# A change to a kernel

A Trainium2 kernel in raw Bass. Each change is traced through the code before it is run; then its result is given, and at the end why.

## The inputs

From the reference program:

~~~python
kernel_name = 'mk_gnn_resnorm_d2_gnn_r8_f3c02a'
~~~

The reference program's inputs, by name, type and shape:

~~~text
x: float32 [1250, 768]
src: int32 [40000]
dst: int32 [40000]
edge_type_3: int32 [40000]
node_type_3: int32 [1250]
L0_gnn_W_fc: float32 [64, 64]
L0_gnn_attn_l: float32 [12, 64]
L0_gnn_attn_r: float32 [12, 64]
L0_gnn_W_res: float32 [64, 64]
L1_gnn_node_emb: float32 [3, 128]
L1_gnn_w_rel1: float32 [3, 896, 896]
L1_gnn_w_root1: float32 [896, 896]
L1_gnn_b1: float32 [896]
L1_gnn_w_rel2: float32 [3, 896, 768]
L1_gnn_w_root2: float32 [896, 768]
L1_gnn_b2: float32 [768]
L1_gnn_w_rel3: float32 [3, 768, 768]
L1_gnn_w_root3: float32 [768, 768]
L1_gnn_b3: float32 [768]
~~~

## The kernel

This version passes the check below. Parts that the changes do not touch are left out, as marked.

~~~python
import itertools
from contextlib import ExitStack
import concourse.bass as bass
from concourse import mybir
ALU = mybir.AluOpType
ACT = mybir.ActivationFunctionType
AX = mybir.AxisListType
F32 = mybir.dt.float32
F32R = mybir.dt.float32r
BF16 = mybir.dt.bfloat16
FP16 = mybir.dt.float16
I32 = mybir.dt.int32
U16 = mybir.dt.uint16
N = 1250
T = 125
NT = N // T
E = 40000
CH = 125
NCH = E // CH
CG = 4
REM_R = 4
LANES = 128
NRUN = NCH // CG
EQ = 4
EJ = NCH // EQ
R = 3
WD = 25
NW = N // WD
WT = T // WD
KEY = R * WD
BANK = NT // 2
MAGIC = 12582912.0
EXACT = 4096.0
WITHIN = "the kernel's own arithmetic keeps 0 <= lo < hi <= NRUN: hi = max(last + 1, 1), lo <= hi - 1"
H = 12
HH = H // 2
HD = 64
D = H * HD
KX = D // 128
D1 = D + 128
SLOPE = 0.2
# ... lines 42 to 48 stand in the diff
        sem = lambda name: ctx.enter_context(nc.semaphore(name))
        with (nc.sbuf_tensor("edges_raw", [EJ, 3, EQ, CH], I32) as raw,
              nc.sbuf_tensor("edges_tile", [EJ, EQ, CH], F32) as stile,
              nc.sbuf_tensor("edges_key", [EJ, EQ, CH], F32) as key,
              nc.sbuf_tensor("edges_rem", [EJ, EQ, CH], F32) as rem):
            flt = raw[:].bitcast(F32)
        oh_key = sb("oh_key", [CH, 2, CG, NT * KEY], BF16)
        sb("edges_rounding", [CH, 16], F32)
        ends = sb("chunk_ends", [EJ, 2, EQ], F32)
# ... lines 58 to 68 stand in the diff
        tabf = sb("table_f", [1, NW], F32)
# ... lines 70 to 77 stand in the diff
        attn = sb("attn", [2 * H, HD], F32)
# ... lines 79 to 87 stand in the diff
        raw_in = sem("raw_in"); conv = sem("conv"); keyed = sem("keyed"); turned = sem("turned")
        edges_ready = sem("edges_ready"); ends_ready = sem("ends_ready"); ends_out = sem("ends_out")
        row_in = sem("row_in"); rem_ready = sem("rem_ready"); consts = sem("consts"); dv = sem("dv")
        rng_ready = sem("rng_ready")
        tab_in = sem("tab_in"); tab_ready = sem("tab_ready")
# ... lines 93 to 97 left out
        half = sem("csum_half"); summed = sem("summed"); turned_c = sem("turned_c"); tp_free = sem("tp_free")
        magic = sem("magic"); csum_kept = sem("csum_kept")
        w_in = sem("w_in"); cleared = sem("cleared"); small_turned = sem("small_turned")
        small_kept = sem("small_kept"); u_sum = sem("u_sum"); u_ready = sem("u_ready"); x_in = sem("x_in")
        xt_turned = sem("xt_turned"); xt_kept = sem("xt_kept"); proj_done = sem("proj_done")
        proj_kept = sem("proj_kept"); proj_out = sem("proj_out")
# ... lines 104 to 113 left out
        def _(sp):
            for n, name in enumerate(("src", "dst", "edge_type_3")):
                sp.dma_start(raw[:, n], io[name].rearrange("(q j p) -> j q p", q=EQ, j=EJ)).then_inc(raw_in, 16)
            for b in range(2):
                sp.dma_start(wfc2[:, b], io["L0_gnn_W_fc"]).then_inc(w_in, 16)
                sp.dma_start(wres2[:, b], io["L0_gnn_W_res"]).then_inc(w_in, 16)
            sp.dma_start(attn[0:H, :], io["L0_gnn_attn_l"]).then_inc(w_in, 16)
            sp.dma_start(attn[H:2 * H, :], io["L0_gnn_attn_r"]).then_inc(w_in, 16)
            sp.dma_start(xs[:], io["x"][0:T, :]).then_inc(x_in, 16)
            sp.wait_ge(ends_ready, 2)
            with nc.allow_non_contiguous_dma(reason="640 numbers"):
                sp.dma_start(dram["ends"].rearrange("m (q j) -> j m q", q=EQ), ends[:]).then_inc(ends_out, 16)
# ... lines 126 to 153 left out
        def _(pool):
            counted = dict(allow_small_or_imprecise_dtypes=True)
# ... lines 156 to 168 left out
        def _(dve):
# ... lines 170 to 194 left out
            for b in range(2):
                q = slice(b * HD, (b + 1) * HD)
                uq = u[q].rearrange("p k c -> p (k c)")
                for m in range(2):
                    at = m * H + b
# ... lines 200 to 240 left out
            items = [dve.alloc_register(f"items_dve{p}") for p in range(2)]
            for p in range(2):
                dve.reg_mov(items[p], 0)
            def one_hots(tt, i):
                w, p = tt * (2 * WT) + i, i % 2
                with dve.Fori(*run_range(dve, w)) as q:
                    n = dve.snap(items[p])
                    for b in range(CG):
                        dve.wait_ge(oh_used[p][b], n)
                        c = q * CG + b
                        nc.vector.tensor_scalar(oh_key[:, p, b], iota_key[:].rearrange("e s r d -> e (s r d)"),
                                                edge[:, 1, bass.ds(c, 1)], minus_w[:, bass.ds(w, 1)],
                                                ALU.subtract, ALU.is_equal).then_inc(oh_ready[p][b], 1)
                    dve.reg_add(items[p], items[p], 1)
            def add_counts(tt, b):
# ... lines 256 to 259 left out
                nc.vector.tensor_tensor(csf[:], stage[0:T, b, 0], stage[0:T, b, 1], ALU.add).then_inc(half, 1)
                dve.wait_ge(half, g + 1)
                nc.vector.tensor_tensor(csf[:], csf[:], stage[0:T, b, 2], ALU.add).then_inc(summed, 1)
# ... lines 263 to 274 left out
        def _(act):
            act.wait_ge(consts, 10)
            def keep_turned(g):
                act.wait_ge(xt_turned, g + 1)
                act.wait_ge(proj_done, g)
                nc.scalar.copy(xT[:], tp[:, 0:2, 0:KX // 2 * T].rearrange("p m (k n) -> p m k n", n=T)).then_inc(xt_kept, 1)
            def keep_products(g):
                act.wait_ge(proj_done, g + 1)
# ... lines 283 to 291 stand in the diff
                if not (isinstance(g, int) and g == 0):
                    act.wait_ge(summed, g - 1)
                for i in range(WT):
                    w = b * WT + i
                    act.wait_ge(win_full[w % 2], tt * WT + w // 2 + 1)
                    for m in range(2):
                        nc.scalar.copy(
                            stage[:, b, :, m * BANK:(m + 1) * BANK, i * WD:(i + 1) * WD],
                            win[0:T + 1, w % 2, m, 0:BANK * KEY].rearrange("p (s r d) -> p r s d", s=BANK, r=R)
# ... lines 301 to 305 left out
            def no_edges(tt, b):
                g = tt * 2 + b
                act.wait_ge(summed, g + 1)
                nc.scalar.copy(csum[:, :, bass.ds(g * T, T)], csf[:]).then_inc(csum_kept, 1)
                act.wait_ge(turned_c, g + 1)
                for m, k in enumerate((4, 4, 2)):
                    nc.scalar.activation(nbr[:, bass.ds(g, 1), m * 4 * T:(m * 4 + k) * T],
                                         tp[0:T, m:m + 1, 0:k * T], ACT.Relu, scale=-NOEDGE,
                                         bias=nob[:]).then_inc(tp_free, 1)
# ... lines 315 to 324 left out
        def _(pe):
            pe.wait_ge(keyed, 2)
            for m, ed in enumerate((rem[:], key[:])):
                for q in range(EQ):
                    ins = nc.tensor.transpose(tp[0:CH, m, q * EJ:(q + 1) * EJ], ed[:, q], ident[0:EJ, 0:EJ])
                ins.then_inc(turned, 1)
# ... lines 331 to 341 left out
            items = [pe.alloc_register(f"items_pe{p}") for p in range(2)]
# ... lines 343 to 347 left out
            def window(tt, w):
# ... lines 349 to 354 left out
                with pe.Fori(lo, hi) as q:
                    n = pe.snap(items[p])
                    for b in range(CG):
                        pe.wait_ge(oh_ready[p][b], n + 1)
                        for m in range(2):
                            ins = nc.tensor.matmul(win[:, p, m, 0:BANK * KEY], oh_rem[:, bass.ds(q, 1), :, b].rearrange("e q s -> e (q s)"),
                                                   oh_key[:, p, b, m * BANK * KEY:(m + 1) * BANK * KEY],
                                                   start=False, stop=False, skip_group_check=True)
                        ins.then_inc(oh_used[p][b], 1)
                    pe.reg_add(items[p], items[p], 1)
                zeros_onto(p, 1, False).then_inc(win_full[p], 1)
            def turn_x(g):
                pe.wait_ge(x_in, g * 16 + 16)
                pe.wait_ge(proj_kept, g * 5)
                if not (isinstance(g, int) and g == 0):
                    pe.wait_ge(tp_free, g * 3 - 3)
                for k in range(KX):
                    ins = nc.tensor.transpose(tp[:, k // 3, (k % 3) * T:(k % 3 + 1) * T],
                                              xs[:, k * 128:(k + 1) * 128], ident[0:T, 0:T])
                ins.then_inc(xt_turned, 1)
            def residual(g):
                pe.wait_ge(xt_kept, g + 1)
                for k in range(KX):
                    nc.tensor.matmul(tp[0:T, k // 3, (k % 3) * 128:(k % 3 + 1) * 128], xT[:, k // 3, k % 3],
                                     wresT[:], start=True, stop=True)
            def scores(g):
# ... lines 381 to 387 stand in the diff
                g = tt * 2 + b
                pe.wait_ge(summed, g + 1)
                pe.wait_ge(proj_kept, (g + (1 if last else 2)) * 5)
                pe.wait_ge(tp_free, g * 3)
                for s in range(NT):
                    ins = nc.tensor.transpose(tp[0:T, s // 4, (s % 4) * T:(s % 4 + 1) * T], csf[:, s],
                                              ident[0:T, 0:T])
                ins.then_inc(turned_c, 1)
# ... lines 396 to 413 left out
def identity(nc, ident):
    with nc.semaphore("id_zero") as id_zero, nc.semaphore("id_done") as id_done, nc.Block() as block:
        @block.gpsimd
        def _(pool):
            nc.gpsimd.memset(ident[:], 0.0).then_inc(id_zero, 1)
            pool.wait_ge(id_zero, 1)
            nc.gpsimd.affine_select(out=ident[:], in_=ident[:], compare_op=ALU.not_equal, fill=1.0, base=0,
# ... lines 421 to 477 stand in the diff
        @block.sync
        def _(sp):
            def load_x(h):
                if h >= 2:
# ... lines 482 to 509 stand in the diff
            sp.dma_start(res, dram["res"].rearrange("(t p) f -> p t f", p=T)).then_inc(res_in, 16)
            sp.wait_ge(inv_ready, 1)
# ... lines 512 to 609 stand in the diff
                if u >= 2:
# ... lines 611 to 641 stand in the diff
                dve.wait_ge(denned, 2 * h + 1)
# ... lines 643 to 689 stand in the diff
                if s == 0:
                    pe.wait_ge(x_in[h % 2], 16 * (h // 2 + 1))
# ... lines 692 to 729 stand in the diff
TY = 64 + R
WS = 3
PA = 7
CHUNKS = [(o + sum((w + 3 - i) // 4 for i in range(j)), (w + 3 - j) // 4) for o, w in ROWS for j in range(4)]
# ... lines 734 to 742 left out
STEPS = []
# ... lines 744 to 763 left out
LAST = STEPS[-1]
# ... lines 765 to 769 left out
def halves_of_chunk(i):
# ... lines 771 to 773 left out
    at = i - next(x.i for x in STEPS if x.n == 2 and x.g == s.g) - 2
    return ((s.g - 1) * 4 + at // 5, at % 5) if 0 <= at < 20 else None
def rgcn_layers(nc, io, dram, out, ident, accT, back, emb_w, g_hi, g_lo, gs, bias, hot, hot_rows, emb_cols, many,
# ... lines 777 to 779 left out
    with ExitStack() as ctx:
        sem = lambda name: ctx.enter_context(nc.semaphore(name))
        sb = lambda name, shape: ctx.enter_context(nc.sbuf_tensor(name, shape, F32))
        pb = ctx.enter_context(nc.psum_tensor("banks", [128, 8, 512], F32))
# ... lines 784 to 869 left out
        def _(pe):
            def aggregate(s, exact):
# ... lines 872 to 884 left out
                for j, (a, b) in enumerate(pairs):
                    if not exact:
                        a, b = f32(a), f32(b)
                    ins = nc.tensor.matmul(pb[0:rows, PA, 0:s.w], a, b, start=j == 0, stop=j == len(pairs) - 1)
# ... lines 889 to 1094 left out
        def _(dve):
# ... lines 1096 to 1125 left out
            def embed(q):
                half = D1 // 2
                dve.wait_ge(emb_hi, q + 1)
                at = emb_w[32:32 + R, q].rearrange("p (c n) -> p c n", c=2)
                nc.vector.tensor_tensor(at, pb[32:32 + R, 2 * q:2 * q + 2, 0:half], f32(at), ALU.subtract).then_inc(emb_lo, 1)
            def split_w(s):
# ... lines 1132 to 1134 left out
                at = (slice(None), s.wi % WS, slice(0, s.mt * 128))
                nc.vector.tensor_tensor(w_lo[at], w_raw[:, s.wi % 2, 0:s.mt * 128], f32(w_hi[at]), ALU.subtract).then_inc(w_lo_done, 1)
            def scale(s):
# ... lines 1138 to 1146 left out
            def split_g(s):
# ... lines 1148 to 1150 left out
                if s.typed:
                    at = g_hi[64:TY, s.gi % 2, 0:s.w]
# ... lines 1153 to 1157 left out
            def low_turned(n, t):
                kt = STEPS[HEADS_OF[n]].kt
                for c in range(2):
                    w = (min(kt, 4 * c + 4) - 4 * c) * 128
                    dve.wait_ge(h_hi_done, H_READY[n - 1] + 2 * t + c + 1)
                    at = (slice(None), t, slice(c * 512, c * 512 + w))
# ... lines 1164 to 1169 left out
            def last_norm(c, stage):
                b, w, at = c % 4, CHUNKS[c][1], c // 4 * 7
# ... lines 1172 to 1186 left out
                else:
# ... lines 1188 to 1190 left out
                    nc.vector.tensor_scalar(tile, tile, mv_b[0:w, b, 0:1], ve_b[0:w, b, 2:3],
                                            ALU.subtract, ALU.mult).then_inc(tail_normed, 1)
# ... lines 1193 to 1204 left out
            for s in STEPS:
# ... lines 1206 to 1218 left out
                if layer is not None:
                    low_turned(s.n, 2 * layer + 1)
# ... lines 1221 to 1224 left out
            for c in range(8, 12):
                for stage in range(3):
                    last_norm(c, stage)
                if c > 8:
                    last_norm(c - 1, 3)
            last_norm(11, 3)
# ... lines 1231 to 1275 stand in the diff
def kernel(**inputs):
    import numpy as np
    import concourse.bacc as bacc
    from concourse.bass_utils import run_bass_kernel_spmd
    nc = bacc.Bacc("TRN2", target_bir_lowering=False, num_devices=1)
    arrays = {f"in_{n}_dram": np.ascontiguousarray(inputs[n]) for n in _INS}
    io = {n: nc.dram_tensor(f"in_{n}_dram", arrays[f"in_{n}_dram"].shape,
                            mybir.dt.from_np(arrays[f"in_{n}_dram"].dtype), kind="ExternalInput").ap() for n in _INS}
    out = nc.dram_tensor("out_0_dram", (N, D), F32, kind="ExternalOutput").ap()
    build(nc, io, out)
    return run_bass_kernel_spmd(nc, [arrays], core_ids=[0]).results[0]["out_0_dram"]
~~~

## The check

Each version is built for the chip and then run in the instruction-level simulator with its race detector on. The run must end, and the outputs must be finite and agree with the reference within bounds. A version can fail by a data race, a semaphore race, a deadlock, NaN or inf, wrong values, a read of memory that it has not written, or a refusal by the build. The simulator fills memory that was never written with NaN and refuses most reads of bytes that still belong to an earlier tile.

## Change 1, to the kernel above

~~~diff
--- before.py
+++ after.py
@@ -42,7 +42,8 @@
 EPS = 1e-5
 NOEDGE = 1e30
 ROWS = [(0, 418), (418, 416), (834, 416)]
-def count_matrices(nc, io, dram, csum, nbr, a1_high, a1_low, a2_col, a_rows, ident):
+def count_matrices(nc, io, dram, csum, nbr, a1_high, a1_low, a2_col, a_rows, under, ident):
+    stage, csf, xs, xT, res, iota_key, row, rowp, num = under
     with ExitStack() as ctx:
         sb = lambda name, shape, dt: ctx.enter_context(nc.sbuf_tensor(name, shape, dt))
         ps = lambda name, shape, dt: ctx.enter_context(nc.psum_tensor(name, shape, dt))
@@ -58,11 +59,7 @@
         edge = sb("edge_cols", [CH, 2, NCH], F32)
         iota_rem = sb("iota_rem", [CH, T, CG], FP16)
         rem16 = sb("rem_16", [CH, NCH], FP16)
-        iota_key = sb("iota_key", [CH, NT, R, WD], U16)
         minus_w = sb("minus_window", [CH, NW], F32)
-        row = sb("ends_row", [NW, 2, NCH], F32)
-        rowp = sb("ends_run", [NW, 2, NRUN], F32)
-        num = sb("run_numbers", [NW, 2, NRUN], F32)
         wst = sb("window_start", [NW, 2], F32)
         hit = sb("hits", [NW, 3, NRUN], F32)
         rng = sb("ranges", [NW, 4], F32)
@@ -70,8 +67,6 @@
         tab = sb("table", [1, NW], I32)
         oh_rem = sb("oh_rem", [CH, NRUN, LANES, CG], BF16)
         zero = sb("zero_a", [CH, LANES], BF16)
-        stage = sb("ct_stage", [T + 1, 2, R, NT, T], F32)
-        csf = sb("csum_f", [T, NT, T], F32)
         nob = sb("noedge_bias", [T, 1], F32)
         wfc2 = sb("wfc2", [HD, 2, HD], F32)
         wres2 = sb("wres2", [HD, 2, HD], F32)
@@ -79,9 +74,6 @@
         attnT = sb("attnT", [HD, 2 * H], F32)
         u = sb("u", [128, KX, 2 * H], F32)
         wresT = sb("wresT", [128, 128], F32)
-        xs = sb("x_tile", [T, D], F32)
-        xT = sb("xT_tile", [128, 2, KX // 2, T], F32)
-        res = sb("res_tile", [T, 2, D // 2], F32)
         win = ps("win", [LANES, 2, 2, 512], F32)
         tp = ps("tp", [128, 3, 512], F32)
         sc = ps("scores", [128, 2, 256], F32)
@@ -283,9 +275,9 @@
                 act.wait_ge(proj_out, g * 16)
                 nc.scalar.copy(res[:], tp[0:T, 0:2, 0:D // 2]).then_inc(proj_kept, 1)
                 nc.scalar.mul(a1_high[:, bass.ds(g, 1), :], sc[0:T, 0:1, 0:H], 1.0 - SLOPE).then_inc(proj_kept, 1)
-                nc.scalar.mul(a1_low[:, bass.ds(g, 1), :], sc[0:T, 0:1, 0:H], SLOPE).then_inc(proj_kept, 1)
+                nc.scalar.mul(a1_low[:, bass.ds(g, 1), :], sc[0:T, 0:1, 0:H], -SLOPE).then_inc(proj_kept, 1)
                 nc.scalar.copy(a2_col[:, bass.ds(g, 1), :], sc[0:T, 0:1, H:2 * H]).then_inc(proj_kept, 1)
-                nc.scalar.copy(a_rows[:, bass.ds(g * T, T)], sc[0:2 * H, 1, 0:T]).then_inc(proj_kept, 1)
+                nc.scalar.copy(a_rows[0:H, bass.ds(g * T, T)], sc[0:H, 1, 0:T]).then_inc(proj_kept, 1)
             def tile(tt, b):
                 g = tt * 2 + b
                 act.wait_ge(stored[b], tt * (16 * (R + 1)))
@@ -381,7 +373,7 @@
                 for k in range(KX):
                     nc.tensor.matmul(sc[0:T, 0, 0:2 * H], xT[:, k // 3, k % 3], u[:, k], start=k == 0, stop=k == KX - 1)
                 for k in range(KX):
-                    ins = nc.tensor.matmul(sc[0:2 * H, 1, 0:T], u[:, k], xT[:, k // 3, k % 3],
+                    ins = nc.tensor.matmul(sc[0:H, 1, 0:T], u[:, k, 0:H], xT[:, k // 3, k % 3],
                                            start=k == 0, stop=k == KX - 1)
                 ins.then_inc(proj_done, 1)
             def turn_sum(tt, b, last=False):
@@ -421,57 +413,60 @@
                                     pattern=[[-1, 128]], channel_multiplier=1).then_inc(id_done, 1)
 NU = H * NT
 YS = 5
-LEAD = 4
 GONE = 1e25
+MAXIMA = [(), (), (0,), (1,), (2,), (3,), (4, 5), (6,), (7,), (8, 9)]
 SPANS = [(0, 512), (512, 512), (1024, N - 1024)]
-def attention(nc, io, dram, x, res, cols, csum, nbr, node, ident):
+R1_SPANS = [(286, 512), (798, N - 798), (0, 286)]
+def attention(nc, io, dram, x, res, share, oT, cols, csum, csum16, nbr, y, node, ident):
     a1_high, a1_low, a2_col, a_rows = cols
+    row_of = lambda h: 32 + 32 * (h % 2)
     hot, hot_rows, emb_cols, many = node
     with ExitStack() as ctx:
         sb = lambda name, shape, dt: ctx.enter_context(nc.sbuf_tensor(name, shape, dt))
         ps = lambda name, shape, dt: ctx.enter_context(nc.psum_tensor(name, shape, dt))
         sem = lambda name: ctx.enter_context(nc.semaphore(name))
-        y = sb("y", [T, YS, N], F32)
         pw = sb("pw", [T, 3, N], F32)
-        a2b = sb("a2_spread", [T, 2, N], F32)
         lowb = sb("low_spread", [T, 2, N], F32)
         junk = sb("junk", [T, 2, N], BF16)
-        oT = sb("oT", [HD + 1, N], F32)
-        share = sb("share", [T, 2, NT // 2, HD], F32)
         wfc = sb("wfc", [HD, HD], F32)
         wfcT = sb("wfcT", [HD + 1, HD + 1], F32)
         tops = sb("tops", [T, NU], F32)
-        steps = sb("bias_steps", [T, 3, NT], F32)
-        low = sb("low_cols", [T, 2, NT], F32)
-        row = sb("low_rows", [NT, T], F32)
+        steps = sb("bias_steps", [T, 6, NT], F32)
+        lows_of = sb("low_cols", [T, 2, 2, NT], F32)
+        row = sb("low_rows", [2 * NT, T], F32)
         den = sb("den", [T, 2, NT // 2], F32)
         rden = sb("rden", [T, 2, NT // 2], F32)
         nt = sb("nt", [T, NT], I32)
         ntf = sb("ntf", [T, NT], F32)
-        kind = pw[:, 1, 0:NT * 96].rearrange("p (t k) -> p t k", t=NT)
+        over = nbr.rearrange("p t n -> p (t n)").bitcast(F32)
+        kind = over[:, 0:NT * 96].rearrange("p (t k) -> p t k", t=NT)
+        kinds_at = over[0:64, NT * 96:NT * 96 + N]
         kind_col = sb("kind_col", [64, 1], F32)
-        kinds_at = pw[0:64, 0]
-        emb = share[0:R].rearrange("p m t f -> p (m t f)")[:, 0:128]
+        emb = lowb[0:R, 0, 0:128]
         part = pw[0:NT * R, 2].rearrange("q (s d) -> q s d", s=NT)
         deg = sb("deg", [NT * R, T], F32)
         top_col = sb("top_col", [NT * R, 1], F32)
         top = sb("top", [1, 1], F32)
-        a1 = ps("a1_spread", [T, 3 * 512], F32)
-        po = ps("head_sums", [HD + 1, 3 * 512], F32)
-        pf = ps("head_out", [128, 2, 512], F32)
-        pd = pf[:, 0]
-        sums = pf[0:T, :, 0:NT // 2 * (HD + 1)].rearrange("p m (t f) -> p m t f", f=HD + 1)
-        turned_low = pf[0:NT, 1, 384:384 + T]
-        small_in = sem("small_in"); wfc_in = sem("wfc_in"); x_in = [sem(f"x_in{b}") for b in range(2)]
-        res_in = sem("res_in"); a2_out = sem("a2_out"); a2_in = [sem(f"a2_in{b}") for b in range(2)]
+        spreads = ps("spreads", [128, 5 * 512], F32)
+        a1, r1 = spreads[0:T, 0:N], spreads[0:T, N:2 * N]
+        pc = ps("head_sums", [128, 3 * 512], F32)
+        po = pc[0:HD + 1]
+        pd = pc[:, 0:512]
+        turned_low = pc[0:2 * NT, N:N + T]
+        turned_emb = spreads[:, 384:384 + R]
+        sums = spreads[0:T, 0:1024].rearrange("p (m c) -> p m c", m=2)[:, :, 0:NT // 2 * (HD + 1)].rearrange(
+            "p m (t f) -> p m t f", f=HD + 1)
+        small_in = sem("small_in"); deg_in = sem("deg_in"); emb_turned = sem("emb_turned"); emb_kept = sem("emb_kept"); wfc_in = sem("wfc_in"); x_in = [sem(f"x_in{b}") for b in range(2)]
+        res_in = sem("res_in")
         low_out = sem("low_out"); low_in = [sem(f"low_in{b}") for b in range(2)]
+        r1_in = [sem(f"r1_in{b}") for b in range(2)]; r1_set = sem("r1_set"); widened = sem("widened"); zed = sem("zed")
         kinds = sem("kinds"); ones = sem("x_ones"); a1_set = sem("a1_set")
         wfc_kept = sem("wfc_kept"); wfc_clear = sem("wfc_clear")
         dc = sem("dv_c0"); inv_ready = sem("inv_ready"); inv_out = sem("inv_out"); deg_turned = sem("deg_turned")
         most_in = sem("most_in"); nodes_read = sem("nodes_read")
         maxed = sem("maxed"); bias_step = sem("bias_step"); low_ready = sem("low_ready"); low_turned = sem("low_turned")
         low_kept = sem("low_kept")
-        risen = sem("risen"); bent = sem("bent"); raised = sem("raised"); weighed = sem("weighed"); summed = sem("summed_e")
+        bent = sem("bent"); raised = sem("raised"); weighed = sem("weighed"); summed = sem("summed_e")
         o_kept = sem("o_kept"); o_turned = sem("o_turned"); denned = sem("denned"); shared = sem("shared")
         res_added = sem("res_added")
         block = ctx.enter_context(nc.Block())
@@ -482,28 +477,21 @@
                     sp.wait_ge(x_in[h % 2], 16 * (h // 2))
                 sp.dma_start(x[:, :, h, 0:HD], io["x"][:, h * HD:(h + 1) * HD].rearrange("(t p) f -> p t f", p=T)
                              ).then_inc(x_in[h % 2], 16)
-            def load_a2(h):
-                if h >= 2:
-                    sp.wait_ge(risen, (h - 1) * NT)
-                sp.dma_start(a2b[:, h % 2], dram["a2"][h:h + 1, :].to_broadcast([T, N])).then_inc(a2_in[h % 2], 16)
             def spread_low(h):
                 sp.wait_ge(low_kept, h + 1)
-                sp.dma_start(dram["low"][h].rearrange("(t p) -> t p", p=T), row[:]).then_inc(low_out, 16)
+                sp.dma_start(dram["low"][h].rearrange("m (t p) -> (m t) p", p=T), row[:]).then_inc(low_out, 16)
                 sp.wait_ge(low_out, 16 * (h + 1))
                 if h >= 2:
-                    sp.wait_ge(bent, (h - 1) * NT)
-                sp.dma_start(lowb[:, h % 2], dram["low"][h:h + 1, :].to_broadcast([T, N])).then_inc(low_in[h % 2], 16)
-            sp.dma_start(dram["a2"], a_rows[H:2 * H, :]).then_inc(a2_out, 16)
+                    sp.wait_ge(r1_set, h - 1)
+                sp.dma_start(a_rows[row_of(h):row_of(h) + 1, :], dram["low"][h, 0:1]).then_inc(r1_in[h % 2], 16)
+                if h >= 2:
+                    sp.wait_ge(zed, (h - 1) * NT)
+                sp.dma_start(lowb[:, h % 2], dram["low"][h, 1:2].to_broadcast([T, N])).then_inc(low_in[h % 2], 16)
             sp.dma_start(wfc[:], io["L0_gnn_W_fc"]).then_inc(wfc_in, 16)
-            sp.wait_ge(a2_out, 16)
-            load_a2(0)
             load_x(0)
+            sp.dma_start(part, dram["deg"].rearrange("t (r s d) -> (t r) s d", r=R, s=NT)).then_inc(deg_in, 16)
             with nc.allow_non_contiguous_dma(reason="1250 numbers"):
                 sp.dma_start(nt[:], io["node_type_3"].rearrange("(t p) -> p t", p=T)).then_inc(small_in, 16)
-            sp.dma_start(emb, io["L1_gnn_node_emb"]).then_inc(small_in, 16)
-            sp.dma_start(kinds_at.bitcast(I32), io["node_type_3"].rearrange("(a n) -> a n", a=1).to_broadcast([64, N])).then_inc(small_in, 16)
-            sp.dma_start(part, dram["deg"].rearrange("t (r s d) -> (t r) s d", r=R, s=NT)).then_inc(small_in, 16)
-            load_a2(1)
             load_x(1)
             spread_low(0)
             spread_low(1)
@@ -512,98 +500,141 @@
             for t in range(NT):
                 sp.dma_start(dram["inv"][:, t * T:(t + 1) * T], deg[t * R:(t + 1) * R, :]).then_inc(inv_out, 16)
             for h in range(2, H):
-                load_a2(h)
                 load_x(h)
                 spread_low(h)
+            sp.wait_ge(maxed, NU)
+            sp.dma_start(kinds_at.bitcast(I32), io["node_type_3"].rearrange("(a n) -> a n", a=1).to_broadcast([64, N])).then_inc(small_in, 16)
+            sp.wait_ge(zed, (H - 1) * NT)
+            sp.dma_start(emb, io["L1_gnn_node_emb"]).then_inc(small_in, 16)
             sp.wait_ge(inv_out, 16 * NT)
             sp.wait_ge(res_in, 16)
         @block.gpsimd
         def _(pool):
             counted = dict(allow_small_or_imprecise_dtypes=True)
-            nc.gpsimd.iota(kind.rearrange("p t (c k) -> p t c k", c=3), [[0, NT], [0, 3], [1, 32]], channel_multiplier=0, **counted).then_inc(kinds, 1)
-            for b in range(2):
-                pool.wait_ge(kinds, b + 1)
-                nc.gpsimd.iota(kind_col[b * 32:(b + 1) * 32], [[0, 1]], channel_multiplier=1, **counted).then_inc(kinds, 1)
-            pool.wait_ge(kinds, 3)
-            nc.gpsimd.memset(emb_cols[:], 0.0).then_inc(kinds, 1)
-            pool.wait_ge(kinds, 4)
-            nc.gpsimd.memset(hot_rows[64:TY].bitcast(F32), 0.0).then_inc(kinds, 1)
-            pool.wait_ge(kinds, 5)
             nc.gpsimd.memset(wfcT[:], 0.0).then_inc(wfc_clear, 1)
             pool.wait_ge(wfc_clear, 1)
             nc.gpsimd.memset(x[:, :, :, HD:HD + 1], 1.0).then_inc(ones, 1)
             pool.wait_ge(ones, 1)
-            def bend(u):
-                h, s = divmod(u, NT)
-                pool.wait_ge(risen, u + 1)
-                if s == 0:
-                    pool.wait_ge(low_in[h % 2], 16 * (h // 2 + 1))
-                nc.gpsimd.tensor_tensor(y[:, u % YS], y[:, u % YS], lowb[:, h % 2], ALU.add).then_inc(bent, 1)
+            def lows(h):
+                a2, at, n = a2_col[:, :, h], [steps[:, j] for j in range(6)], h * 7
+                pool.wait_ge(maxed, (h + 1) * NT)
+                pool.wait_ge(low_ready, 2 * h)
+                nc.gpsimd.tensor_tensor(at[0], tops[:, h * NT:(h + 1) * NT], a2, ALU.add).then_inc(bias_step, 1)
+                nc.gpsimd.tensor_scalar(at[5], a2, SLOPE, None, ALU.mult).then_inc(bias_step, 1)
+                pool.wait_ge(bias_step, n + 1)
+                nc.gpsimd.tensor_scalar(at[1], at[0], 0.0, 1.0 - SLOPE, ALU.max, ALU.mult).then_inc(bias_step, 1)
+                nc.gpsimd.tensor_scalar(at[2], at[0], SLOPE, None, ALU.mult).then_inc(bias_step, 1)
+                pool.wait_ge(bias_step, n + 4)
+                nc.gpsimd.tensor_tensor(at[3], at[1], at[2], ALU.add).then_inc(bias_step, 1)
+                nc.gpsimd.tensor_scalar(at[4], at[0], -GONE, None, ALU.is_gt).then_inc(bias_step, 1)
+                pool.wait_ge(bias_step, n + 6)
+                nc.gpsimd.tensor_tensor(at[3], at[3], at[4], ALU.mult).then_inc(bias_step, 1)
+                pool.wait_ge(bias_step, n + 7)
+                if h >= 2:
+                    pool.wait_ge(low_turned, h - 1)
+                nc.gpsimd.tensor_tensor(lows_of[:, h % 2, 0], a2, at[3], ALU.subtract).then_inc(low_ready, 1)
+                nc.gpsimd.tensor_tensor(lows_of[:, h % 2, 1], at[5], at[3], ALU.subtract).then_inc(low_ready, 1)
+            def weights(u):
+                pool.wait_ge(raised, u + 1)
+                if u == 0:
+                    pool.wait_ge(nodes_read, 2)
+                if u >= 3:
+                    pool.wait_ge(summed, u - 2)
+                nc.gpsimd.tensor_tensor(pw[:, u % 3], y[:, u % YS], csum[:, u % NT], ALU.mult).then_inc(weighed, 1)
             def add(h):
                 pool.wait_ge(shared, h + 1)
                 if h == 0:
                     pool.wait_ge(res_in, 16)
                 at = res[:, :, h * HD:(h + 1) * HD]
-                nc.gpsimd.tensor_tensor(at, share[:].rearrange("p m t f -> p (m t) f"), at, ALU.add).then_inc(res_added, 1)
+                nc.gpsimd.tensor_tensor(at, share.rearrange("p m t f -> p (m t) f"), at, ALU.add).then_inc(res_added, 1)
+            def kinds_and_zeros():
+                pool.wait_ge(maxed, NU)
+                nc.gpsimd.iota(kind.rearrange("p t (c k) -> p t c k", c=3), [[0, NT], [0, 3], [1, 32]], channel_multiplier=0, **counted).then_inc(kinds, 1)
+                for b in range(2):
+                    pool.wait_ge(kinds, b + 1)
+                    nc.gpsimd.iota(kind_col[b * 32:(b + 1) * 32], [[0, 1]], channel_multiplier=1, **counted).then_inc(kinds, 1)
+                pool.wait_ge(kinds, 3)
+                nc.gpsimd.memset(emb_cols[:], 0.0).then_inc(kinds, 1)
+                pool.wait_ge(kinds, 4)
+                nc.gpsimd.memset(hot_rows[64:TY].bitcast(F32), 0.0).then_inc(kinds, 1)
+                pool.wait_ge(kinds, 5)
+            lows(0)
+            lows(1)
             for u in range(NU):
                 h, s = divmod(u, NT)
-                bend(u)
-                if s == 7 and h:
-                    add(h - 1)
+                weights(u)
+                if s == NT - 1 and h + 2 < H:
+                    lows(h + 2)
+                if s == 3 and h >= 2:
+                    add(h - 2)
+                if s == 5 and h == H - 2:
+                    kinds_and_zeros()
+            add(H - 2)
             add(H - 1)
         @block.scalar
         def _(act):
-            def lift(u):
+            def bend(u):
                 h, s = divmod(u, NT)
-                if s == 0:
-                    act.wait_ge(a2_in[h % 2], 16 * (h // 2 + 1))
-                if u >= YS:
-                    act.wait_ge(weighed, u - YS + 1)
-                nc.scalar.activation(y[:, u % YS], a2b[:, h % 2], ACT.Relu, scale=1.0 - SLOPE,
-                                     bias=a1_high[:, s, h:h + 1]).then_inc(risen, 1)
+                act.wait_ge(zed, u + 1)
+                nc.scalar.activation(y[:, u % YS], y[:, u % YS], ACT.Relu, scale=-1.0,
+                                     bias=a1_low[:, s, h:h + 1]).then_inc(bent, 1)
             def exponent(u):
-                h, s = divmod(u, NT)
                 act.wait_ge(bent, u + 1)
-                nc.scalar.activation(y[:, u % YS], y[:, u % YS], ACT.Exp, bias=a1_low[:, s, h:h + 1]).then_inc(raised, 1)
+                nc.scalar.activation(y[:, u % YS], y[:, u % YS], ACT.Exp, scale=-1.0).then_inc(raised, 1)
+            def keep_low(h):
+                act.wait_ge(low_turned, h + 1)
+                act.wait_ge(low_out, 16 * h)
+                nc.scalar.copy(row[:], turned_low).then_inc(low_kept, 1)
             def keep_sums(h):
                 act.wait_ge(summed, (h + 1) * NT)
+                act.wait_ge(low_turned, min(h + 3, H))
                 act.wait_ge(o_turned, h)
-                nc.scalar.copy(oT[:], po[:, 0:N]).then_inc(o_kept, 1)
-            for u in range(LEAD):
-                lift(u)
+                nc.scalar.copy(oT, po[:, 0:N].rearrange("p (t n) -> p t n", t=NT)).then_inc(o_kept, 1)
+            for t in range(NT):
+                nc.scalar.copy(csum[:, t], csum16[:, t]).then_inc(widened, 1)
+            keep_low(0)
+            keep_low(1)
+            bend(0)
             for u in range(NU):
                 h, s = divmod(u, NT)
+                if u + 1 < NU:
+                    bend(u + 1)
                 exponent(u)
-                if s == 1 and h:
+                if s == 2 and h:
                     keep_sums(h - 1)
-                if u + LEAD < NU:
-                    lift(u + LEAD)
+                    if h + 1 < H:
+                        keep_low(h + 1)
             keep_sums(H - 1)
         @block.vector
         def _(dve):
-            def node_tables():
-                dve.wait_ge(small_in, 64)
-                dve.wait_ge(kinds, 5)
-                nc.vector.tensor_copy(ntf[:], nt[:]).then_inc(dc, 1)
-                nc.vector.tensor_copy(kinds_at, kinds_at.bitcast(I32)).then_inc(dc, 1)
+            def degrees():
+                dve.wait_ge(deg_in, 16)
                 nc.vector.tensor_reduce(deg[:], part.rearrange("q s d -> q d s"), AX.X, ALU.add).then_inc(dc, 1)
-                dve.wait_ge(dc, 3)
-                nc.vector.tensor_tensor(hot[:], kind[:, :, 0:TY],
-                                        ntf[:, :, None].to_broadcast([T, NT, TY]), ALU.is_equal)
-                nc.vector.tensor_scalar(hot_rows[0:64], kinds_at, kind_col[:], None, ALU.is_equal)
+                dve.wait_ge(dc, 1)
                 nc.vector.tensor_reduce(top_col[:], deg[:], AX.X, ALU.max).then_inc(most_in, 1)
                 nc.vector.tensor_scalar(deg[:], deg[:], 1.0, None, ALU.max).then_inc(dc, 1)
-                dve.wait_ge(dc, 4)
+                dve.wait_ge(dc, 2)
                 nc.vector.reciprocal(deg[:], deg[:]).then_inc(inv_ready, 1)
                 dve.wait_ge(deg_turned, 2)
-                for c in range(3):
-                    nc.vector.tensor_copy(emb_cols[:, c * 32:c * 32 + R], pd[:, 64:64 + R])
                 nc.vector.tensor_reduce(top[:], pd[0:1, 0:NT * R], AX.X, ALU.max).then_inc(nodes_read, 1)
                 dve.wait_ge(wfc_clear, 1)
                 nc.vector.tensor_copy(wfcT[0:HD, 0:HD], pd[0:HD, 128:128 + HD]).then_inc(wfc_kept, 1)
                 nc.vector.memset(wfcT[HD:HD + 1, HD:HD + 1], 1.0).then_inc(wfc_kept, 1)
                 dve.wait_ge(nodes_read, 1)
-                nc.vector.tensor_scalar(many[:], top[:], EXACT, None, ALU.is_gt)
+                nc.vector.tensor_scalar(many[:], top[:], EXACT, None, ALU.is_gt).then_inc(nodes_read, 1)
+            def kind_tables():
+                dve.wait_ge(small_in, 48)
+                dve.wait_ge(kinds, 5)
+                nc.vector.tensor_copy(ntf[:], nt[:]).then_inc(dc, 1)
+                nc.vector.tensor_copy(kinds_at, kinds_at.bitcast(I32)).then_inc(dc, 1)
+                dve.wait_ge(dc, 4)
+                nc.vector.tensor_tensor(hot[:], kind[:, :, 0:TY],
+                                        ntf[:, :, None].to_broadcast([T, NT, TY]), ALU.is_equal)
+                nc.vector.tensor_scalar(hot_rows[0:64], kinds_at, kind_col[:], None, ALU.is_equal)
+            def emb_columns():
+                dve.wait_ge(emb_turned, 1)
+                for c in range(3):
+                    nc.vector.tensor_copy(emb_cols[:, c * 32:c * 32 + R], turned_emb).then_inc(emb_kept, 1)
             def best(u):
                 h, t = divmod(u, NT)
                 dve.wait_ge(a1_set, h + 1)
@@ -611,31 +642,17 @@
                     dve.wait_ge(maxed, u - 1)
                 nc.vector.tensor_tensor_reduce(junk[:, u % 2], a1[:, 0:N], nbr[:, t], 1.0, -NOEDGE / 10,
                                                ALU.subtract, ALU.max, tops[:, u:u + 1]).then_inc(maxed, 1)
-            def lows(h):
-                a2, at = a2_col[:, :, h], [steps[:, n] for n in range(3)]
-                dve.wait_ge(maxed, (h + 1) * NT)
-                nc.vector.tensor_tensor(at[0], tops[:, h * NT:(h + 1) * NT], a2, ALU.add).then_inc(bias_step, 1)
-                dve.wait_ge(bias_step, h * 3 + 1)
-                nc.vector.scalar_tensor_tensor(out=at[1], in0=at[0], scalar=SLOPE, in1=at[0],
-                                               op0=ALU.mult, op1=ALU.max).then_inc(bias_step, 1)
-                dve.wait_ge(bias_step, h * 3 + 2)
-                nc.vector.scalar_tensor_tensor(out=at[2], in0=at[1], scalar=-GONE, in1=at[1],
-                                               op0=ALU.is_gt, op1=ALU.mult).then_inc(bias_step, 1)
-                dve.wait_ge(bias_step, h * 3 + 3)
-                if h >= 2:
-                    dve.wait_ge(low_turned, h - 1)
-                nc.vector.scalar_tensor_tensor(out=low[:, h % 2], in0=a2, scalar=SLOPE, in1=at[2],
-                                               op0=ALU.mult, op1=ALU.subtract).then_inc(low_ready, 1)
-            def keep_low(h):
-                dve.wait_ge(low_turned, h + 1)
-                dve.wait_ge(low_out, 16 * h)
-                nc.vector.tensor_copy(row[:], turned_low).then_inc(low_kept, 1)
-            def weights(u):
-                dve.wait_ge(raised, u + 1)
-                if u >= 3:
-                    dve.wait_ge(summed, u - 2)
-                nc.vector.scalar_tensor_tensor(out=pw[:, u % 3], in0=y[:, u % YS], scalar=1.0, in1=csum[:, u % NT],
-                                               op0=ALU.min, op1=ALU.mult).then_inc(weighed, 1)
+            def bend_low(u):
+                h, s = divmod(u, NT)
+                dve.wait_ge(r1_set, h + 1)
+                if s == 0:
+                    dve.wait_ge(low_in[h % 2], 16 * (h // 2 + 1))
+                if u == 0:
+                    dve.wait_ge(widened, NT)
+                if u >= YS:
+                    dve.wait_ge(weighed, u - YS + 1)
+                nc.vector.scalar_tensor_tensor(out=y[:, u % YS], in0=r1, scalar=a1_high[:, s, h:h + 1],
+                                               in1=lowb[:, h % 2], op0=ALU.add, op1=ALU.max).then_inc(zed, 1)
             def divide(h):
                 dve.wait_ge(o_turned, h + 1)
                 nc.vector.tensor_scalar(den[:], sums[:, :, :, HD], 1e-30, None, ALU.max).then_inc(denned, 1)
@@ -643,47 +660,52 @@
                 nc.vector.reciprocal(rden[:], den[:]).then_inc(denned, 1)
                 dve.wait_ge(denned, 2 * h + 2)
                 dve.wait_ge(res_added, h)
-                nc.vector.tensor_tensor(share[:], sums[:, :, :, 0:HD],
+                nc.vector.tensor_tensor(share, sums[:, :, :, 0:HD],
                                         rden[:, :, :, None].to_broadcast([T, 2, NT // 2, HD]), ALU.mult).then_inc(shared, 1)
             for t in range(NT):
                 best(t)
-            lows(0)
-            best(NT)
-            best(NT + 1)
-            keep_low(0)
-            node_tables()
-            for t in range(2, NT):
+            degrees()
+            for t in range(NT):
                 best(NT + t)
-            lows(1)
-            for u in range(NU):
-                h, s = divmod(u, NT)
-                more = h + 2 < H
-                if s == NT - 1 and more:
-                    best(u + 2 * NT)
-                weights(u)
-                if s == 0 and h + 1 < H:
-                    keep_low(h + 1)
-                if s < NT - 1 and more:
-                    best(u + 2 * NT)
-                if s == 3 and h:
-                    divide(h - 1)
-                if s == NT - 1 and more:
-                    lows(h + 2)
+            for h in range(H):
+                for s in range(NT):
+                    bend_low(h * NT + s)
+                    if h >= 2 and s == 1:
+                        divide(h - 2)
+                    if h + 2 < H:
+                        for t in MAXIMA[s]:
+                            best((h + 2) * NT + t)
+            kind_tables()
+            emb_columns()
+            divide(H - 2)
             divide(H - 1)
         @block.tensor
         def _(pe):
             def spread(h):
                 if h:
                     pe.wait_ge(maxed, h * NT)
-                for o, w in SPANS:
-                    ins = nc.tensor.matmul(a1[:, o:o + w], ident[0:H, h:h + 1].to_broadcast([H, T]), a_rows[0:H, o:o + w], start=True, stop=True)
+                for i, (o, w) in enumerate(SPANS):
+                    if h >= 2 and i == 2:
+                        pe.wait_ge(zed, (h - 2) * NT + 3)
+                    if h >= 4 and i == 0:
+                        pe.wait_ge(shared, h - 3)
+                    ins = nc.tensor.matmul(a1[:, o:o + w], ident[0:H, h:h + 1].to_broadcast([H, T]), a_rows[0:H, o:o + w],
+                                           start=True, stop=True)
                 ins.then_inc(a1_set, 1)
+            def spread_r1(h):
+                at = slice(row_of(h), row_of(h) + 1)
+                pe.wait_ge(r1_in[h % 2], 16 * (h // 2 + 1))
+                pe.wait_ge(zed, h * NT)
+                for o, w in R1_SPANS:
+                    if o == 0:
+                        pe.wait_ge(maxed, min(h + 2, H) * NT)
+                    ins = nc.tensor.matmul(r1[:, o:o + w], ident[at, at].to_broadcast([1, T]), a_rows[at, o:o + w],
+                                           start=True, stop=True)
+                ins.then_inc(r1_set, 1)
             def turn_low(h):
-                pe.wait_ge(low_ready, h + 1)
+                pe.wait_ge(low_ready, 2 * h + 2)
                 pe.wait_ge(low_kept, h)
-                if h >= 3:
-                    pe.wait_ge(shared, h - 2)
-                nc.tensor.transpose(turned_low, low[:, h % 2], ident[0:T, 0:T]).then_inc(low_turned, 1)
+                nc.tensor.transpose(turned_low, lows_of[:, h % 2].rearrange("p m t -> p (m t)"), ident[0:T, 0:T]).then_inc(low_turned, 1)
             def gather(u):
                 h, s = divmod(u, NT)
                 pe.wait_ge(weighed, u + 1)
@@ -692,38 +714,47 @@
                     if h == 0:
                         pe.wait_ge(ones, 1)
                     pe.wait_ge(o_kept, h)
+                    pe.wait_ge(low_kept, min(h + 2, H))
+                    if h == 0:
+                        pe.wait_ge(wfc_kept, 2)
+                        pe.wait_ge(nodes_read, 1)
                 for o, w in SPANS:
                     ins = nc.tensor.matmul(po[:, o:o + w], x[:, s, h], pw[:, u % 3, o:o + w], start=s == 0, stop=s == NT - 1)
                 ins.then_inc(summed, 1)
             def turn_sums(h):
                 pe.wait_ge(o_kept, h + 1)
-                pe.wait_ge(low_kept, min(h + 3, H))
+                pe.wait_ge(maxed, min(h + 4, H) * NT)
                 pe.wait_ge(shared, h)
-                if h == 0:
-                    pe.wait_ge(wfc_kept, 2)
-                    pe.wait_ge(nodes_read, 1)
                 for t in range(NT):
-                    ins = nc.tensor.matmul(sums[:, t // 5, t % 5], oT[:, t * T:(t + 1) * T], wfcT[:], start=True, stop=True)
+                    ins = nc.tensor.matmul(sums[:, t // 5, t % 5], oT[:, t], wfcT[:], start=True, stop=True)
                 ins.then_inc(o_turned, 1)
             spread(0)
             pe.wait_ge(wfc_in, 16)
-            nc.tensor.transpose(pd[0:HD, 128:128 + HD], wfc[:], ident[0:HD, 0:HD])
-            pe.wait_ge(small_in, 64)
-            nc.tensor.transpose(pd[:, 64:64 + R], emb, ident[0:R, 0:R]).then_inc(deg_turned, 1)
+            nc.tensor.transpose(pd[0:HD, 128:128 + HD], wfc[:], ident[0:HD, 0:HD]).then_inc(deg_turned, 1)
             spread(1)
-            turn_low(0)
             pe.wait_ge(most_in, 1)
             nc.tensor.transpose(pd[0:1, 0:NT * R], top_col[:], ident[0:NT * R, 0:NT * R]).then_inc(deg_turned, 1)
+            turn_low(0)
+            turn_low(1)
+            spread_r1(0)
             spread(2)
             for u in range(NU):
                 h, s = divmod(u, NT)
-                if s == 0 and h + 1 < H:
-                    turn_low(h + 1)
-                if s == NT - 1 and h + 3 < H:
+                gather(u)
+                if s == 6 and h + 1 < H:
+                    spread_r1(h + 1)
+                    if h >= 1:
+                        turn_sums(h - 1)
+                if s == 7 and h + 3 < H:
                     spread(h + 3)
-                gather(u)
-                if s == 0 and h:
-                    turn_sums(h - 1)
+                if s == NT - 1 and h + 2 < H:
+                    turn_low(h + 2)
+                if h == H - 1 and s == 3:
+                    pe.wait_ge(small_in, 48)
+                    pe.wait_ge(shared, H - 2)
+                    nc.tensor.transpose(turned_emb, emb, ident[0:R, 0:R]).then_inc(emb_turned, 1)
+            pe.wait_ge(emb_kept, 3)
+            turn_sums(H - 2)
             turn_sums(H - 1)
 KH = D1 // 128
 WIDE = max(w for _, w in ROWS)
@@ -1231,45 +1262,57 @@
 def build(nc, io, out):
     dram = {name: nc.dram_tensor("s_" + name, list(shape), F32, kind="Internal").ap() for name, shape in {
         "ends": (2, NCH), "ct": (R, N, N), "deg": (NT, R * NT * T), "x1": (N, D), "inv": (R, N),
-        "res": (N, D), "a2": (H, N), "low": (H, N)}.items()}
+        "res": (N, D), "low": (H, 2, N)}.items()}
     sb = nc.sbuf_tensor
     with ExitStack() as ctx:
         t = lambda name, shape, dt=F32: ctx.enter_context(sb(name, shape, dt))
         ident = t("ident", [128, 128])
         identity(nc, ident)
-        with sb("csum", [128, NT * N], U16) as c, sb("nbr", [128, NT * N], BF16) as m:
+        with (sb("ct_stage", [T + 1, 2, R, NT, T], F32) as stage, sb("csum_f", [T, NT, T], F32) as csf, sb("x_tile", [T, D], F32) as xs,
+              sb("xT_tile", [128, 2, KX // 2, T], F32) as xT, sb("res_tile", [T, 2, D // 2], F32) as res_tile,
+              sb("iota_key", [CH, NT, R, WD], U16) as iota_key, sb("ends_row", [NW, 2, NCH], F32) as row,
+              sb("ends_run", [NW, 2, NRUN], F32) as rowp, sb("run_numbers", [NW, 2, NRUN], F32) as num):
+            under = stage, csf, xs, xT, res_tile, iota_key, row, rowp, num
+        with sb("csum", [128, NT * N], F32) as c, sb("nbr", [128, NT * N], BF16) as m:
             csum, nbr = (a[0:T].rearrange("p (t n) -> p t n", t=NT) for a in (c, m))
         accT = t("accT", [128, KH, N])
         with sb("back", [128, 4, D], F32) as back:
             pass
         emb_w = t("emb_w", [128, R + 1, D1], F32R)
-        t("under_counts", [128, 256])
-        with sb("g_hi", [128, 2, WIDE], F32R) as g_hi, sb("gs", [128, WIDE], F32) as gs, sb("bias_cols", [128, 3, KH], F32) as bias:
+        w_hi = t("w_hi", [128, WS, D1], F32R)
+        hot = t("hot", [T, NT, TY], F32R)
+        hot_rows = t("hot_rows", [TY, N], F32R)
+        emb_cols = t("emb_cols", [128, TY])
+        g_lo = t("g_lo", [128, 2, WIDE], F32R)
+        gs = t("gs", [128, WIDE])
+        inv = t("inv", [128, 2, WIDE])
+        with sb("x1_tiles", [T, 2, D], F32) as x1_tiles, sb("bias_cols", [128, 3, KH], F32) as bias:
             pass
         a1_high = t("a1_high", [T, NT, H])
         a1_low = t("a1_low", [T, NT, H])
         a2_col = t("a2_col", [T, NT, H])
-        a_rows = t("a_rows", [2 * H, N])
-        count_matrices(nc, io, dram, csum, nbr, a1_high, a1_low, a2_col, a_rows, ident)
-        hot = t("hot", [T, NT, TY], F32R)
-        hot_rows = t("hot_rows", [TY, N], F32R)
-        emb_cols = t("emb_cols", [128, TY])
+        a_rows = t("a_rows", [65, N])
         many = t("many", [1, 1], I32)
+        with sb("under_y", [128, 26070], F32), sb("y", [T, YS, N], F32) as y:
+            csum16 = y[:].rearrange("p u n -> p (u n)").bitcast(U16).rearrange("p (t n) -> p t n", t=NT)
+        count_matrices(nc, io, dram, csum16, nbr, a1_high, a1_low, a2_col, a_rows, under, ident)
         with sb("x", [T, NT, D1], F32) as x_place:
+            share = x_place[:, :, D1 - HD:D1].rearrange("p (m t) f -> p m t f", m=2)
             x = x_place[:, :, 0:H * (HD + 1)].rearrange("p t (h f) -> p t h f", f=HD + 1)
         h_hi = t("h_hi", [T, NT, D1], F32R)
         with sb("res", [T, NT, D1], F32) as res_place:
             res = res_place[:, :, 0:D]
+            oT = res_place[0:HD + 1, :, D:D + T]
         h_lo = t("h_lo", [T, NT, D1], F32R)
-        attention(nc, io, dram, x, res, (a1_high, a1_low, a2_col, a_rows), csum, nbr, (hot, hot_rows, emb_cols, many), ident)
+        attention(nc, io, dram, x, res, share, oT, (a1_high, a1_low, a2_col, a_rows), csum, csum16, nbr, y, (hot, hot_rows, emb_cols, many), ident)
         ct0 = t("ct_in0", [T, NT, WIDE], F32R)
         with sb("emb_raw", [128, R + 1, D1], F32) as emb_raw:
             pass
         ct1 = t("ct_in1", [T, NT, WIDE], F32R)
-        rgcn_layers(nc, io, dram, out, ident, accT, back, emb_w, g_hi, t("g_lo", [128, 2, WIDE], F32R), gs, bias,
+        rgcn_layers(nc, io, dram, out, ident, accT, back, emb_w, t("g_hi", [128, 2, WIDE], F32R), g_lo, gs, bias,
                     hot, hot_rows, emb_cols, many, x, res, h_hi, h_lo, (ct0, ct1), emb_raw,
-                    t("w_hi", [128, WS, D1], F32R), t("w_lo", [128, WS, D1], F32R), t("w_raw", [128, 2, D1]),
-                    t("inv", [128, 2, WIDE]), t("x1_tiles", [T, 2, D]))
+                    w_hi, t("w_lo", [128, WS, D1], F32R), t("w_raw", [128, 2, D1]),
+                    inv, x1_tiles)
 _INS = ["x", "src", "dst", "edge_type_3", "node_type_3", "L0_gnn_W_fc", "L0_gnn_attn_l", "L0_gnn_attn_r",
         "L0_gnn_W_res", "L1_gnn_node_emb", "L1_gnn_w_rel1", "L1_gnn_w_root1", "L1_gnn_b1", "L1_gnn_w_rel2",
         "L1_gnn_w_root2", "L1_gnn_b2", "L1_gnn_w_rel3", "L1_gnn_w_root3", "L1_gnn_b3"]
~~~

### Trace

1. Hunks in order.
 - `count_matrices` takes nine scratch buffers from `under`.
 - `a1_low` becomes -SLOPE·a1. `a_rows` keeps H rows, and the row scores shrink to `sc[0:H]`.
 - `attention`: `y`, `share`, `oT` are passed in, `a2b` goes, `steps`/`lows_of`/`row` grow. `kind`, `kinds_at` move into `nbr`, `emb` into `lowb`. PSUM becomes `spreads` (5 banks) and `pc` (3 banks).
 - Sync: `low` has two rows per head; `r1_in` is new.
 - GpSimd does `lows`, `weights`, `add`. ScalarE does widening, `bend`, `exponent`, `keep_low`, `keep_sums`. VectorE does `best`, `bend_low`, `divide`.
 - PE: `spread_r1` is new and the order changes.
 - `build`: new placement, with `under_y` of 26070 floats in front of `y`.

2. Arithmetic. `low[h,0]` = a2-M and `low[h,1]` = 0.2·a2-M. `bend_low` gives max(0.8·a1+a2-M, 0.2·a2-M). `bend` gives Relu(-z-0.2·a1) = max(0, M-lrelu(a1+a2)). `exponent` with `scale=-1.0` gives exp(min(0, e-M)), the old value with its `ALU.min` 1. With no neighbour, `at[4]` is 0 and M is 0. The values agree.

3. Row operands. `row_of(h)` is 32 or 64. `a_rows` has 65 rows, and `ident[at, at]` is the 1.0 at (32,32) or (64,64). Both operands start on the same 32-row boundary. Row 32 is rewritten for h=2 only after `r1_set` 1. This is sound.

4. PSUM banks of `spreads`. `a1` holds columns 0..1249 and `r1` 1250..2499. Bank 2 holds `a1` 1024..1249 and `r1` 0..285. The Trainium skill's PSUM page makes PE writing while VectorE accesses the same bank and quadrant a collision. Can `spread(3)` meet `bend_low`? It waits `maxed` 30, and its third span waits `zed` 13. After `bend_low(12)` VectorE goes to `best(30)`, which waits `a1_set` 4. The third span of `spread_r1(1)` waits `maxed` 30, and `bend_low(10)` waits `r1_set` 2. `turn_sums(0)` writes banks 0 and 1 after `maxed` 40; `spread(4)` waits `shared` 1 before reusing them. These close.

5. Bank 2 of `pc`. `turned_low` is at 1250..1374, beside `po` 1024..1249. `turn_low(2)` comes after `gather(9)`, the stop of the group, and `gather(10)` waits `o_kept` 1 and `low_kept` 3. `keep_sums(0)` waits `low_turned` 3 before reading. No open group is cleared.

6. Can these waits lock up? `gather(10)` needs `keep_low(2)`, after `exponent(12)`, which follows `bend(13)` and needs `zed` 14. `bend_low(13)` needs `weighed` 9, whose last unit 8 needs `summed` 6. PE has already summed 10. `spread(3)` at s=7 needs `zed` 13, so `bend_low(12)` and `weighed` 8; unit 7 needs `raised` 8. All are available. At the tail `turn_sums(9)` runs in head 10 at s=6. `emb_turned` waits `shared` 10, met by `divide(9)` in head 11. `divide(10)` waits `res_added` 10, met by `add(9)` in head 11. `emb_kept` reaches 3 before `turn_sums(10)`. No cycle.

7. Counts. `dc` runs 1, 2 in `degrees` and 3, 4 in `kind_tables`. `kinds` ends at 5. `small_in` is 16·3 = 48. `bias_step` takes seven per head. They agree.

8. `under` against `nbr`. The scratch is 30000+5000+3072+3000+3072+1500+2560+640+640 = 49484 bytes, inside the 50000 of `csum`. `kind` and `kinds_at` use 3840+5000 = 8840 bytes of `nbr`. `hot` starts about 10080 bytes past the start of `nbr`, so it clears them. `emb_cols` and `hot_rows` are cleared only after `maxed` NU.

9. Is `y` clear of the buffers that `attention` opens? From the address after `many`, `under_y` puts `y` at 26070·4 = 104280. `x`/`h_hi` and `res`/`h_lo` take 2·35840 = 71680. The rest, unrounded: `pw` 15000, `lowb` 10000, `junk` 5000, `wfc` 256, `wfcT` 260, `tops` 480, `steps` 240, `lows_of` 160, `row` 500, `den`+`rden`+`nt`+`ntf` 160, `kind_col` 4, `deg` 500, `top_col` 4, `top` 4: 32568. The end is 104248, only 32 bytes below `y`.

10. Are sizes rounded? The kernel carries `edges_rounding`, 16 floats = 64 bytes, after `oh_key`. The edge buffers it overlays are 6000+3·2000 = 12000 bytes, equal to `oh_key`. Rounding to 32 gives 6016+3·2016 = 12064, exactly 64 more; rounding to 16 would need nothing and to 64 would need 160. So the code points at 32-byte rounding.

11. Recount at 32: 15008+10016+5024 = 30048; then 256, 288, 480, 256, 160, 512, four times 64, 32 bring the start of `deg` to 32288. `deg` takes 512, `top_col` 32, `top` 32: end 32864. `y` starts at 104288-71680 = 32608. So `deg[:, 80:125]`, `top_col` and `top` lie on the first words of `y[:, 0]`. The overlap does not depend on the base address.

12. Who touches those bytes? ScalarE reads them as `csum16[:, 0]` in the widening copies. VectorE writes `deg` in `degrees`, after `deg_in` and the `best` calls, with no wait on `widened`; that wait first appears in `bend_low(0)`. Nothing orders the two. Later Sync sends `deg` to `dram["inv"]`, while `bend_low(0)` writes `y[:, 0]` without waiting `inv_out`. Both pairs are unordered accesses to the same SBUF bytes, and the second could also spoil the reciprocals.

13. Total space. With 32-byte rounding the base is 83520, and `y` ends at 83520+104288+25000 = 212808, within the limit of about 208 KiB. `count_matrices` needs about 102688 past the base, below 104288, so `csum16` is safe there. The printed `rgcn_layers` operands end near 209952; its inner buffers are left out.

14. Weighing. Schedule, banks and arithmetic hold. The one fault found is the placement of `y` over `deg`, resting on 32-byte rounding inferred from `edges_rounding`. If it holds, the first report is a race between the `csum16` widening and the `deg` writes. If sizes are packed tightly, `y` clears `top` by 32 bytes and the version should pass. The forecast is a data race, with real doubt left by the inferred rounding.

Verdict before the run: it fails with a data race (chance of passing: 50 in 100).

### Result

The version failed with a data race.

~~~text
RaceCondition: Single-core race (core 0)
WRITE(deg) without proper synchronization with prior op READ(y) which is Activation instruction #201, but this WRITE is only synchronized with Activation instructions through #200.
Prior Instruction I-3920 : ACT TensorCopy out=[dt.float32@csum_set:[[12500, 125], [1, 1250]]] in=[dt.uint16@y_set:[[12500, 125], [1, 1250]]]  update:S[widened]++1
Current Instruction I-4525 : DVE TensorReduce wait:S[deg_in]>=16 out=[dt.float32@deg_set:[[125, 30], [1, 125]]] in=[dt.float32@pw_set+2500:[[3750, 30], [1, 125], [125, 10]]] op=AluOpType.add axis=AxisListType.X  update:S[dv_c0]++1
  Fi
~~~

## Trying a fix

Steps 11 and 12 found this: I-3920 is the `widened` copy reading `csum16[:, 0]` in `y`, and I-4525 is the unordered `deg` reduction. Moving `deg` between `nbr` and `a1_high` separates both racing pairs and leaves `top_col` and `top` below `y`; enlarging `under_y` would exceed the limit of about 208 KiB.

~~~diff
--- before.py
+++ after.py
@@ -418,5 +418,5 @@
 SPANS = [(0, 512), (512, 512), (1024, N - 1024)]
 R1_SPANS = [(286, 512), (798, N - 798), (0, 286)]
-def attention(nc, io, dram, x, res, share, oT, cols, csum, csum16, nbr, y, node, ident):
+def attention(nc, io, dram, x, res, share, oT, cols, csum, csum16, nbr, y, deg, node, ident):
     a1_high, a1_low, a2_col, a_rows = cols
     row_of = lambda h: 32 + 32 * (h % 2)
@@ -445,5 +445,4 @@
         emb = lowb[0:R, 0, 0:128]
         part = pw[0:NT * R, 2].rearrange("q (s d) -> q s d", s=NT)
-        deg = sb("deg", [NT * R, T], F32)
         top_col = sb("top_col", [NT * R, 1], F32)
         top = sb("top", [1, 1], F32)
@@ -1274,5 +1273,5 @@
               sb("ends_run", [NW, 2, NRUN], F32) as rowp, sb("run_numbers", [NW, 2, NRUN], F32) as num):
             under = stage, csf, xs, xT, res_tile, iota_key, row, rowp, num
-        with sb("csum", [128, NT * N], F32) as c, sb("nbr", [128, NT * N], BF16) as m:
+        with sb("csum", [128, NT * N], F32) as c, sb("nbr", [128, NT * N], BF16) as m, sb("deg", [NT * R, T], F32) as deg:
             csum, nbr = (a[0:T].rearrange("p (t n) -> p t n", t=NT) for a in (c, m))
         accT = t("accT", [128, KH, N])
@@ -1305,5 +1304,5 @@
             oT = res_place[0:HD + 1, :, D:D + T]
         h_lo = t("h_lo", [T, NT, D1], F32R)
-        attention(nc, io, dram, x, res, share, oT, (a1_high, a1_low, a2_col, a_rows), csum, csum16, nbr, y, (hot, hot_rows, emb_cols, many), ident)
+        attention(nc, io, dram, x, res, share, oT, (a1_high, a1_low, a2_col, a_rows), csum, csum16, nbr, y, deg, (hot, hot_rows, emb_cols, many), ident)
         ct0 = t("ct_in0", [T, NT, WIDE], F32R)
         with sb("emb_raw", [128, R + 1, D1], F32) as emb_raw:
~~~

At 32-byte rounding, `deg` begins 75040 bytes past the end of `ident` and ends at 75552, below `a1_high` at 76512. Only `inv` overlays it, and that is used after `attention`. Without `deg`, the end falls from 32864 to 32352, below `y` at 32608. Total space does not grow. A second fault that the early report hid remains possible, but the printed schedule closes, so a pass is likelier than not. Chance of passing: 77 in 100.

The patched version passed the check.

The pass confirms that the build accepts `deg` beside `nbr` and that no second fault stopped the check (not run on a chip). The patch cures the fault: the bytes become separate, with no wait added and no part of the change given up. Of the cause's "both racing pairs", the message reports one; the other is step 12's reading. Slot 1 of `pw` would also hold `deg`, if `weights(1)` waited for all of `inv_out`; that follows from the printed lines.

## Why change 1 failed

The deciding rule is that engines run unsynchronised, so accesses of two engines to the same bytes, at least one of them a write, need an order made by semaphores, directly or through a chain; the Trainium skill's overview page calls such access a real hazard. Before the change `attention` allocated both `y` and `deg` in one live stack, so their bytes were disjoint and needed no order. A chip could be harmed too (not run): `bend_low(0)` can overwrite reciprocals in `deg` before Sync has sent them to `dram["inv"]`.

The trace in hindsight. The forecast was right, by the true cause. Steps 9 to 12 decided it: the tight sum, 32-byte rounding, `deg` over `y`, and the missing wait on `widened`. Step 10 is false in "to 64 would need 160": `oh_key` would itself grow to 12032, so 12160 − 12032 = 128. Its 32-byte conclusion stands. The result removes the doubt of step 14, since tight packing would leave `deg` clear of `y`. In step 13 the figure for `rgcn_layers` is without its inner buffers, which stand on left-out lines.

To carry over. When a buffer is pinned by a hand-sized filler and another function allocates scratch beneath it, sum the scratch with every tensor rounded to 32 bytes, then check that each tensor reaching past the pinned start is ordered against every user of those bytes wherever one of the two accesses writes.
